# Layer-0 projection: building the seven-product weights inside the first projection, and later GpSimd sums for the second half in `project7`

A Trainium2 kernel in Tile, reviewed for correctness before it was run.

## The reference

~~~python
import numpy as np
import jax
import jax.numpy as jnp
def _softmax(x, axis=-1):
    return jax.nn.softmax(x, axis=axis)
def _gelu(x):
    return jax.nn.gelu(x, approximate=True)
def _silu(x):
    return jax.nn.silu(x)
def _sigmoid(x):
    return jax.nn.sigmoid(x)
def _layernorm(x, axis=-1, eps=1e-5):
    m = jnp.mean(x, axis=axis, keepdims=True)
    v = jnp.var(x, axis=axis, keepdims=True)
    return (x - m) / jnp.sqrt(v + eps)
def _scatter_add(tgt, idx, src, axis=0):
    return tgt.at[idx].add(src)
def _segment_sum(src, seg, n):
    return jax.ops.segment_sum(src, seg, n)
kernel_name = 'mk_conv_seq_d2_conv_nchw512_cebb35'
def setup_inputs(seed: int = 0):
    np.random.seed(seed)
    _w = jnp.asarray
    def _rec_inputs():
        import jax
        import jax.numpy as jnp
        _gk = jax.random.key(seed)
        x = -0.0002928 + 1 * jax.random.normal(jax.random.fold_in(_gk, 1), (8, 512, 32, 32), jnp.float32)
        return x
    x = _rec_inputs()
    def _L0_conv_setup():
        import jax, jax.numpy as jnp
        import numpy as np
        import math
        N_BITS = 8
        NUM_GROUPS = 32
        NUM_HEADS = 8
        EPS = 1e-05
        def fake_quant(x):
            levels = 2 ** N_BITS - 1
            xmin = jnp.minimum(x.min(), 0.0)
            xmax = jnp.maximum(x.max(), 0.0)
            scale = jnp.maximum((xmax - xmin) / levels, 1e-08)
            zp = jnp.round(-xmin / scale)
            xq = jnp.clip(jnp.round(x / scale) + zp, 0, levels)
            return (xq - zp) * scale
        def group_norm(x, w, b):
            B, C, T = x.shape
            xg = x.reshape(B, NUM_GROUPS, C // NUM_GROUPS, T)
            mean = xg.mean(axis=(2, 3), keepdims=True)
            var = xg.var(axis=(2, 3), keepdims=True)
            xg = (xg - mean) * jax.lax.rsqrt(var + EPS)
            return xg.reshape(B, C, T) * w[None, :, None] + b[None, :, None]
        key = jax.random.key(seed)
        ks = jax.random.split(key, 7)
        C = 512
        x = jax.random.normal(ks[0], (8, C, 32, 32), dtype=jnp.float32)
        gn_w = jnp.ones((C,), jnp.float32)
        gn_b = jnp.zeros((C,), jnp.float32)
        qkv_w = jax.random.normal(ks[1], (3 * C, C), jnp.float32) * (1.0 / math.sqrt(C))
        qkv_b = jax.random.normal(ks[2], (3 * C,), jnp.float32) * 0.01
        proj_w = jax.random.normal(ks[3], (C, C), jnp.float32) * (1.0 / math.sqrt(C))
        proj_b = jax.random.normal(ks[4], (C,), jnp.float32) * 0.01
        return {'x': x, 'gn_w': gn_w, 'gn_b': gn_b, 'qkv_w': qkv_w, 'qkv_b': qkv_b, 'proj_w': proj_w, 'proj_b': proj_b}
    _L0_conv_all = _L0_conv_setup()
    _L0_conv_in = {k: v for k, v in _L0_conv_all.items() if k in ('gn_w', 'gn_b', 'qkv_w', 'qkv_b', 'proj_w', 'proj_b', )}
    del _L0_conv_all
    def _L1_conv_setup():
        import jax, jax.numpy as jnp
        import numpy as np
        GROUPS = 32
        EPS = 1e-05
        def group_norm(x, w, b):
            B, C, H, W = x.shape
            g = x.reshape(B, GROUPS, C // GROUPS, H * W)
            mu = g.mean(axis=(2, 3), keepdims=True)
            var = g.var(axis=(2, 3), keepdims=True)
            g = (g - mu) * jax.lax.rsqrt(var + EPS)
            g = g.reshape(B, C, H, W)
            return g * w[None, :, None, None] + b[None, :, None, None]
        key = jax.random.key(seed)
        ks = jax.random.split(key, 6)
        B, C, H, W = (4, 512, 64, 64)
        s = 1.0 / np.sqrt(C)
        return {'x': jax.random.normal(ks[0], (B, C, H, W), dtype=jnp.float32), 'gn_w': jnp.ones((C,), dtype=jnp.float32), 'gn_b': jnp.zeros((C,), dtype=jnp.float32), 'wq': jax.random.normal(ks[1], (C, C), dtype=jnp.float32) * s, 'bq': jnp.zeros((C,), dtype=jnp.float32), 'wk': jax.random.normal(ks[2], (C, C), dtype=jnp.float32) * s, 'bk': jnp.zeros((C,), dtype=jnp.float32), 'wv': jax.random.normal(ks[3], (C, C), dtype=jnp.float32) * s, 'bv': jnp.zeros((C,), dtype=jnp.float32), 'wp': jax.random.normal(ks[4], (C, C), dtype=jnp.float32) * s, 'bp': jnp.zeros((C,), dtype=jnp.float32)}
    _L1_conv_all = _L1_conv_setup()
    _L1_conv_in = {k: v for k, v in _L1_conv_all.items() if k in ('gn_w', 'gn_b', 'wq', 'bq', 'wk', 'bk', 'wv', 'bv', 'wp', 'bp', )}
    del _L1_conv_all
    return {
        "x": x,
        "L0_conv_gn_w": _L0_conv_in["gn_w"],
        "L0_conv_gn_b": _L0_conv_in["gn_b"],
        "L0_conv_qkv_w": _L0_conv_in["qkv_w"],
        "L0_conv_qkv_b": _L0_conv_in["qkv_b"],
        "L0_conv_proj_w": _L0_conv_in["proj_w"],
        "L0_conv_proj_b": _L0_conv_in["proj_b"],
        "L1_conv_gn_w": _L1_conv_in["gn_w"],
        "L1_conv_gn_b": _L1_conv_in["gn_b"],
        "L1_conv_wq": _L1_conv_in["wq"],
        "L1_conv_bq": _L1_conv_in["bq"],
        "L1_conv_wk": _L1_conv_in["wk"],
        "L1_conv_bk": _L1_conv_in["bk"],
        "L1_conv_wv": _L1_conv_in["wv"],
        "L1_conv_bv": _L1_conv_in["bv"],
        "L1_conv_wp": _L1_conv_in["wp"],
        "L1_conv_bp": _L1_conv_in["bp"],
    }
def reference(x, L0_conv_gn_w, L0_conv_gn_b, L0_conv_qkv_w, L0_conv_qkv_b, L0_conv_proj_w, L0_conv_proj_b, L1_conv_gn_w, L1_conv_gn_b, L1_conv_wq, L1_conv_bq, L1_conv_wk, L1_conv_bk, L1_conv_wv, L1_conv_bv, L1_conv_wp, L1_conv_bp):
    import jax
    import jax.numpy as jnp
    def _L0_conv_ref(x, gn_w, gn_b, qkv_w, qkv_b, proj_w, proj_b):
        import jax, jax.numpy as jnp
        import numpy as np
        import math
        N_BITS = 8
        NUM_GROUPS = 32
        NUM_HEADS = 8
        EPS = 1e-05
        def fake_quant(x):
            levels = 2 ** N_BITS - 1
            xmin = jnp.minimum(x.min(), 0.0)
            xmax = jnp.maximum(x.max(), 0.0)
            scale = jnp.maximum((xmax - xmin) / levels, 1e-08)
            zp = jnp.round(-xmin / scale)
            xq = jnp.clip(jnp.round(x / scale) + zp, 0, levels)
            return (xq - zp) * scale
        def group_norm(x, w, b):
            B, C, T = x.shape
            xg = x.reshape(B, NUM_GROUPS, C // NUM_GROUPS, T)
            mean = xg.mean(axis=(2, 3), keepdims=True)
            var = xg.var(axis=(2, 3), keepdims=True)
            xg = (xg - mean) * jax.lax.rsqrt(var + EPS)
            return xg.reshape(B, C, T) * w[None, :, None] + b[None, :, None]
        b, c, *spatial = x.shape
        T = int(np.prod(spatial))
        xf = x.reshape(b, c, T)
        h = group_norm(xf, gn_w, gn_b)
        qkv = jnp.einsum('oc,bct->bot', qkv_w, h) + qkv_b[None, :, None]
        qkv = qkv.reshape(b * NUM_HEADS, -1, T)
        ch = qkv.shape[1] // 3
        q, k, v = jnp.split(qkv, 3, axis=1)
        q = fake_quant(q)
        k = fake_quant(k)
        v = fake_quant(v)
        scale = 1.0 / math.sqrt(math.sqrt(ch))
        w = jnp.einsum('bct,bcs->bts', q * scale, k * scale)
        w = jax.nn.softmax(w.astype(jnp.float32), axis=-1).astype(q.dtype)
        a = jnp.einsum('bts,bcs->bct', w, v)
        a = a.reshape(b, c, T)
        a = jnp.einsum('oc,bct->bot', proj_w, a) + proj_b[None, :, None]
        return (xf + a).reshape(b, c, *spatial)
    def _L1_conv_ref(x, gn_w, gn_b, wq, bq, wk, bk, wv, bv, wp, bp):
        import jax, jax.numpy as jnp
        import numpy as np
        GROUPS = 32
        EPS = 1e-05
        def group_norm(x, w, b):
            B, C, H, W = x.shape
            g = x.reshape(B, GROUPS, C // GROUPS, H * W)
            mu = g.mean(axis=(2, 3), keepdims=True)
            var = g.var(axis=(2, 3), keepdims=True)
            g = (g - mu) * jax.lax.rsqrt(var + EPS)
            g = g.reshape(B, C, H, W)
            return g * w[None, :, None, None] + b[None, :, None, None]
        B, C, H, W = x.shape
        h = group_norm(x, gn_w, gn_b)
        t = h.reshape(B, C, H * W).transpose(0, 2, 1)
        q = jnp.einsum('bnc,dc->bnd', t, wq) + bq
        k = jnp.einsum('bnc,dc->bnd', t, wk) + bk
        v = jnp.einsum('bnc,dc->bnd', t, wv) + bv
        scale = 1.0 / jnp.sqrt(jnp.asarray(C, dtype=x.dtype))
        qk = jnp.einsum('bnd,bmd->bnm', q, k) * scale
        attn = jax.nn.softmax(qk, axis=-1)
        out = jnp.einsum('bnm,bmd->bnd', attn, v)
        proj = jnp.einsum('bnc,dc->bnd', out, wp) + bp
        return x + proj.transpose(0, 2, 1).reshape(B, C, H, W)
    def _gn(v, G=32, eps=1e-5):
        B_, C_, H_, W_ = v.shape
        g = v.reshape(B_, G, C_ // G, H_, W_)
        m = jnp.mean(g, axis=(2, 3, 4), keepdims=True)
        s = jnp.var(g, axis=(2, 3, 4), keepdims=True)
        return ((g - m) / jnp.sqrt(s + eps)).reshape(v.shape)
    def _ln_c(v, eps=1e-6):
        m = jnp.mean(v, axis=1, keepdims=True)
        s = jnp.var(v, axis=1, keepdims=True)
        return (v - m) / jnp.sqrt(s + eps)
    def _ln_t(v, eps=1e-5):
        m = jnp.mean(v, axis=-1, keepdims=True)
        s = jnp.var(v, axis=-1, keepdims=True)
        return (v - m) / jnp.sqrt(s + eps)
    def _to_tokens(v):
        B_, C_, H_, W_ = v.shape
        return v.reshape(B_, C_, H_ * W_).transpose(0, 2, 1)
    def _from_tokens(t, like):
        B_, C_, H_, W_ = like.shape
        return t.transpose(0, 2, 1).reshape(B_, C_, H_, W_)
    x = _L0_conv_ref(x, L0_conv_gn_w, L0_conv_gn_b, L0_conv_qkv_w, L0_conv_qkv_b, L0_conv_proj_w, L0_conv_proj_b)
    x = _L1_conv_ref(x, L1_conv_gn_w, L1_conv_gn_b, L1_conv_wq, L1_conv_bq, L1_conv_wk, L1_conv_bk, L1_conv_wv, L1_conv_bv, L1_conv_wp, L1_conv_bp)
    return x
~~~

## The kernel before

This version passed the check below.

Parts that the change does not touch are left out, as marked.

~~~python
import math
from contextlib import ExitStack
import concourse.bass as bass
import concourse.tile as tile
from concourse import bass_isa, mybir
from concourse._compat import with_exitstack
from concourse.masks import make_identity
F32 = mybir.dt.float32
BF = mybir.dt.bfloat16
F16 = mybir.dt.float16
I32 = mybir.dt.int32
AF = mybir.ActivationFunctionType
ALU = mybir.AluOpType
AX = mybir.AxisListType
P = 128
B, C, HH, WW = 8, 512, 32, 32
T = HH * WW
CC = C // P
NT = T // P
NH = T // 512
HEADS = 8
PAIRS = HEADS // 2
CH = C // HEADS
GS = C // 32
EPS = 1e-5
LEVELS = 255.0
MAGIC = 1.5 * 2.0**23
SM1 = 1.0 / math.sqrt(C)
RS_LO, RS_HI = 1e-30, 1e20
RS0_LO, RS0_HI = 1.0 / 60000.0, 1.0 / 256.0
ALIKE = 8.0
LEAD = 2
IN_ORDER = mybir.DependencyInfo(mybir.DependencyClass.NoSync, mybir.DependencyReason.DATA)
V_GN0W, V_GN0B, V_PB0, V_GN1W, V_GN1B, V_BQ, V_BK, V_BP, V_BV, V_QKB = range(0, 40, 4)
V_HB = V_QKB + 2 * PAIRS
V_N = V_HB + HEADS
# ... lines 37 to 47 left out
):
    nc = tc.nc
    PSUM = bass.MemoryType.PSUM
    class InOrder:
# ... lines 52 to 55 left out
        def after(self, ins):
            tc.add_manual_dep(self.latest, ins.name, IN_ORDER, reason="order")
        def __getattr__(self, name):
            op = getattr(self.engine, name)
            def call(*args, **kw):
                ins = self.latest = op(*args, **kw).ins
                if InOrder.planned:
                    if name == "dma_start":
                        self.t = max(self.t, pe.t) + 0.5
                    if self.last is not None:
                        tc.add_manual_dep(ins, self.last.name, IN_ORDER, reason="order")
                    self.last = ins
            return call
        def do(self, cost, work, ready=None):
# ... lines 70 to 74 left out
            return self.t
        def later(self, name, cost, work, ready=0.0, within=30.0):
            if InOrder.planned:
                self.chores.append((name, cost, work, max(ready, pe.t), pe.t + within))
# ... lines 79 to 85 left out
        def fill(self, limit):
            if self is dve:
                act.fill(limit)
            while True:
# ... lines 90 to 102 left out
                self.begin(best[1])
        def settle(self, what, left=0):
            while True:
                at = [i for i, c in enumerate(self.chores) if c[0] == what]
# ... lines 107 to 109 left out
    dve, act, pe = InOrder(nc.vector), InOrder(nc.scalar), InOrder(nc.tensor)
    def elements(n):
        return 0.21 + n * 0.957e-3
    def chore():
# ... lines 114 to 118 left out
    const = ctx.enter_context(tc.tile_pool(name="const", bufs=1))
    small = ctx.enter_context(tc.tile_pool(name="small", bufs=4))
    dram = ctx.enter_context(tc.tile_pool(name="dram", bufs=1, space=bass.MemoryType.DRAM))
    vec = const.tile([P, V_N], F32, name="vec")
    act.dma_start(vec, vecs)
    ones = const.tile([P, P], F32, name="ones")
    dve.memset(ones, 1.0)
    fourth = const.tile([P, P], F32, name="fourth")
    nc.gpsimd.memset(fourth, 4.0 / P)
    ones16 = const.tile([P, P // 4], F16, name="ones16")
    nc.gpsimd.memset(ones16, 1.0)
    mhalf = const.tile([P, CC], F32, name="mhalf")
    nc.gpsimd.memset(mhalf, -0.5)
    nc.gpsimd.tensor_tensor(
        const.tile([P, 1], F32, name="first_pow"), fourth[:, 0:1], mhalf[:, 0:1], ALU.pow
    )
    gavg = const.tile([P, P], F32, name="gavg")
    dve.memset(gavg, 0.0)
    with tc.tile_pool(name="band", bufs=1) as band:
        low = band.tile([P, 32], F32, name="low")
        dve.memset(low[:, 0:GS], 1.0)
        dve.memset(low[:, GS:32], 0.0)
        low_t = band.tile([P, 32], F32, name="low_t")
# ... lines 142 to 147 left out
    def mm(ps, lhsT, rhs, **kw):
# ... lines 149 to 153 left out
        if last_mm[0] is not None:
            tc.add_manual_dep(ins, last_mm[0].name, IN_ORDER, reason="order")
        last_mm[0] = ins
    def stat_tiles(n, nm):
        return (
            small.tile([P, n, NH, 6], F32, tag=f"gst{n}", name=f"gst_{nm}"),
            small.tile([P, n, 2], F32, tag=f"gmv{n}", name=f"gmv_{nm}"),
# ... lines 161 to 165 left out
    ):
# ... lines 167 to 179 left out
        d = small.tile([P, n], F32, tag=f"gd{n}", name=f"gd_{nm}")
        mean = small.tile([P, n], F32, tag=f"gmean{n}", name=f"gmean_{nm}")
# ... lines 182 to 190 left out
        rstd = small.tile([P, n], F32, tag=f"grstd{n}", name=f"grstd_{nm}")
# ... lines 192 to 209 left out
    q_d = [[dram.tile([P, T], F32, tag=f"q{b}_{j}", name=f"q_d{b}_{j}") for j in range(PAIRS)]
           for b in range(B)]
    k_d = [[dram.tile([P, T], F32, tag=f"k{b}_{j}", name=f"k_d{b}_{j}") for j in range(PAIRS)]
           for b in range(B)]
    v_d = [dram.tile([P, NT, C], F32, tag=f"v{b}", name=f"v_d{b}") for b in range(B)]
    scl = const.tile([P, 3], F32, name="scl")
    rcp = const.tile([P, 3], F32, name="rcp")
    bhi = const.tile([P, 3], F32, name="bhi")
    esc = const.tile([P, 1], F32, name="esc")
    flag = const.tile([P, 1], I32, name="flag")
    with ExitStack() as fast:
        wts = fast.enter_context(tc.tile_pool(name="wts", bufs=1))
        def pair_ps(name):
            return ps_s.tile([P, 2, 512], F32, tag="s", name=name)
        def av_bank(name):
            return ps_v.tile([P, 512], F32, tag="v", name=name)
        def score_bank(name):
            return pair_ps(name)[:, 0, :]
        def bank(name):
            return ps_o.tile([P, 512], F32, tag="o", name=name)
        wa = wts.tile([P, 7, CC // 2, C // 2], F32, name="wa")
        gb = wts.tile([P, CC], F32, name="gb")
        ob = wts.tile([P, CC], F32, name="ob")
        raw_p = fast.enter_context(tc.tile_pool(name="raw", bufs=2))
        l1p = fast.enter_context(tc.tile_pool(name="l1p", bufs=1))
        wm_d = [dram.tile([P, 2, CC // 2, C // 2], F32, tag=f"wm{n}", name=f"wm_d{n}") for n in range(4)]
        x1_d = [[[dram.tile([P, 2, 512], F32, tag=f"x1_{b}_{r}_{hf}", name=f"x1_d{b}_{r}_{hf}")
                  for hf in range(NH)] for r in range(2)] for b in range(B)]
        NR0, NR1 = B * PAIRS * 16, B * NH * 4
        rcs = l1p.tile([P, NR0 + NR1], F32, name="rcs")
        N_MAX = PAIRS * B * NH
# ... lines 241 to 248 left out
        rs_d = [dram.tile([4, 512], F32, tag=f"rs{n}", name=f"rs_d{n}") for n in range(B * PAIRS)]
        rs1_d = [dram.tile([4, P], F32, tag=f"rs1{n}", name=f"rs1_d{n}") for n in range(B * NH)]
# ... lines 251 to 276 left out
        with tc.tile_pool(name="p1w", bufs=1) as p1w, tc.tile_pool(name="p1", bufs=3) as p1, tc.tile_pool(
            name="p1o", bufs=4
        ) as p1o, tc.tile_pool(name="ps_1", bufs=8, space=PSUM) as ps_1:
            def one(name):
                return ps_1.tile([P, 512], F32, tag="b", name=name)
            wqkv = p1w.tile([P, CC, 3 * C], F32, name="wqkv")
# ... lines 283 to 288 left out
            def load_folded(tag, ij):
                two = l1p.tile([P, 2, CC, C], F32, tag=tag, name=f"wn_{tag}")
# ... lines 291 to 293 left out
            def load_x(b):
                xs[b] = p1.tile([P, CC, T], F32, tag="x", name=f"x1_{b}")
                for cc in range(CC):
                    nc.sync.dma_start(xs[b][:, cc, :], x_v[b, :, cc, :])
                    if b == 0:
                        nc.sync.dma_start(wqkv[:, cc, 0:C], w_qkv[:, cc, 0:C])
            def norm(b, parts=1, fine=False):
                hs[b] = xt = xs.pop(b)
                n = CC // parts
# ... lines 303 to 311 left out
            room = l1p.tile([P, 6, 512], F32, tag="g", name="room")
# ... lines 313 to 317 left out
            ] + [room[:, 4:6, :]]
            def tt_behind(*args):
                dve.tensor_tensor(*args)
                dve.after(normed)
# ... lines 322 to 349 left out
            def token_sums(b):
                a, b_, c, d = quarters(b)
                cs[b] = t = l1p.tile(
# ... lines 353 to 370 left out
            def qk_block(b, j):
# ... lines 372 to 376 left out
                u = p1o.tile([P, 2, 512], F32, tag="u", bufs=2, name=f"u_{b}_{j}")
                u4 = p1o.tile([P, 512], F32, tag="u4", bufs=1, name=f"u4_{b}_{j}")
                q = p1o.tile([P, T], F32, tag="qk", name=f"q1_{b}_{j}")
                k = p1o.tile([P, T], F32, tag="qk", name=f"k1_{b}_{j}")
# ... lines 381 to 419 left out
            def v_block(b, n):
# ... lines 421 to 427 left out
                u = l1p.tile([P, 2, 2, C // 2], F32, tag="rs", name=f"uv_{b}_{n}")
                u4 = l1p.tile([P, 2, C // 2], F32, tag="rs1", name=f"uv4_{b}_{n}")
                v = [p1o.tile([P, 2, C], F32, tag="v2", bufs=3, name=f"v1_{b}_{n}_{i}")
# ... lines 431 to 471 left out
            vb = p1w.tile([P, 2, C], F32, name="vb")
# ... lines 473 to 475 left out
            gbb = l1p.tile([P, CC, 32], F32, tag="acc1", name="gbb")
            widen(gbb, vec[:, V_GN0B : V_GN0B + CC])
            qkb = p1w.tile([P, 2 * PAIRS], F32, name="qkb")
            def bias(i):
                by_channel, by_row = weigh(
                    one, p1o.tile([P, 512], F32, tag="u4", bufs=1, name=f"wsum_{i}"),
# ... lines 482 to 517 left out
            for t in (0, 1, PAIRS, PAIRS + 1):
# ... lines 519 to 533 left out
                qk = p1o.tile([P, T], F32, tag="qk", name=f"qk1_0_{t}")
# ... lines 535 to 554 left out
            TURNS = (0, 0, 2, 0, 0, 2, 0, 2, 0, 0, 2, 1, 1, 2, 1, 1, 2, 1, 2, 1, 1)
# ... lines 556 to 571 left out
        ext = const.tile([P, 6], F32, name="ext")
# ... lines 573 to 580 left out
        exa = const.tile([P, 6], F32, name="exa")
# ... lines 582 to 585 left out
        zp = const.tile([P, 3], F32, name="zp")
# ... lines 587 to 592 left out
        ps_s = fast.enter_context(tc.tile_pool(name="ps_s", bufs=2, space=PSUM))
        ps_v = fast.enter_context(tc.tile_pool(name="ps_v", bufs=2, space=PSUM))
        ps_o = fast.enter_context(tc.tile_pool(name="ps_o", bufs=2, space=PSUM))
        qkp = fast.enter_context(tc.tile_pool(name="qkp", bufs=2))
        ptp = fast.enter_context(tc.tile_pool(name="ptp", bufs=4))
        partp = fast.enter_context(tc.tile_pool(name="partp", bufs=6))
        aop = fast.enter_context(tc.tile_pool(name="aop", bufs=5))
        l2p = fast.enter_context(tc.tile_pool(name="l2p", bufs=1))
        xp = fast.enter_context(tc.tile_pool(name="xp", bufs=3))
        ptp1 = fast.enter_context(tc.tile_pool(name="ptp1", bufs=2))
        kept_u = l2p.tile([P, 3, 2, 256], F32, name="kept_u")
# ... lines 604 to 607 left out
        HALF = (slice(0, CH), slice(CH, P))
        QUAD = P // 4
# ... lines 610 to 618 left out
        def inverse(sm, rows, at, scratch, nm):
            act.do(0.27, lambda: act.copy(rows, sm))
            k = rows.shape[-1] // QUAD
            spread = small.tile([P, 16], F32, tag="spread", name=f"spread_{nm}")[:, 0:k]
# ... lines 623 to 634 left out
        def load_pair(b, j):
            nm = f"{b}_{j}"
            raws = []
            def fetch(i, src):
                if (b, j, i) == (0, 0, 2):
                    raw = aop.tile([P, NH, 512], F32, tag="ao", name="raw_first").rearrange(
                        "p h n -> p (h n)"
                    )
                else:
                    raw = raw_p.tile([P, T], F32, tag="raw", name=f"raw_{nm}_{i}")
# ... lines 645 to 652 left out
            qt = qkp.tile([P, T], BF, tag="q", name=f"q_{nm}")
            kt = qkp.tile([P, T], BF, tag="k", name=f"k_{nm}")
            vt = qkp.tile([P, NT, P], F16, tag="v", name=f"v_{nm}")
            todo = (qt, kt, vt.rearrange("p t d -> p (t d)"))
            if b == 0:
                vfs[j] = xp.tile([P, 2, 256], F32, tag="x", name=f"vf_{nm}")[:, :, 0:P]
# ... lines 659 to 675 left out
        def attention():
# ... lines 677 to 682 left out
            aside = l2p.tile([P, 3, NT // 2, 256], F32, tag="vsum", name="aside")
            def scores(u):
# ... lines 685 to 700 left out
                else:
                    pt = ptp.tile([P, 2, 512], F32, tag="p", name=f"pt_{nm}_{s}")
# ... lines 703 to 708 left out
            def split(u):
# ... lines 710 to 714 left out
                two = partp.tile([P, 2, 2, 512], F16, tag="two", name=f"two_{b}_{j}_{hf}_{s}")
# ... lines 716 to 771 left out
            def finish(b, j, hf):
                nm = f"{b}_{j}"
                if hf == 0:
                    settle("ao")
                    ao[b, j] = aop.tile([P, NH, 512], F32, tag="ao", name=f"ao_{nm}")
                    rss[b, j] = l1p.tile([P, NH, 512], F32, tag="rs", name=f"rs_{nm}")
# ... lines 778 to 784 left out
                apart = small.tile([P, 2, 16], F32, tag="apart", name=f"apart_{nm}")
# ... lines 786 to 794 left out
                def spread():
# ... lines 796 to 798 left out
                    nc.sync.dma_start(rs_d[n].rearrange("r (p k) -> (r p) k", k=16), r)
                    for i, r in enumerate(HALF):
                        nc.sync.dma_start(
                            rs[r], rs_d[n][2 * i : 2 * i + 2, :].partition_broadcast(CH)
                        )
                    dve.later("ao", elements(1100), divide, dve.t + 7.0, 20.0)
                dve.later("ao", 0.4, spread, pe.t + 5.0, 8.0)
            for u in (0, 2, 4):
                for i in (u, u + 1):
# ... lines 808 to 810 left out
            for u in range(0, len(units), 4):
                b, j, hf, s = units[u]
                if hf == 0 and s == 0:
                    n = b * PAIRS + j + 1
                    if n < B * PAIRS:
                        pairs[divmod(n, PAIRS)] = load_pair(*divmod(n, PAIRS))
                    settle("qv")
                def two(what, v):
                    if v < len(units):
# ... lines 820 to 849 left out
                yield 6.0 + (hf == NH - 1 and s == NT - 4), b + last
        xts, sums, wms, wps, mvs = {}, {}, {}, {}, {}
        def load_x2(b, dma):
            xts[b] = l1p.tile([P, CC, T], F32, tag="h", name=f"h2_{b}")
            for hf in range(NH):
                dma(xts[b][:, :, bass.ts(hf, 512)], x_v[b, :, :, bass.ts(hf, 512)])
        def load_wp(b, dma):
            wps[b] = l2p.tile([P, CC, C], F32, tag="sums", name=f"wp0_{b}")
            dma(wps[b], w_sq[WP0])
        wp_d = dram.tile([P, 7, CC // 2, C // 2], F32, name="wp_d")
        def make_wp(b):
            a11, a12, a21, a22 = (
                wps[b][:, 2 * k : 2 * k + 2, r * 256 : (r + 1) * 256]
                for r in range(2) for k in range(2)
            )
            s1, s2, s3 = (kept_u[:, i] for i in range(3))
            s4 = wp_last("made")
            tt(s1, a21, a22, ALU.add)
            tt(s2, s1, a11, ALU.subtract)
            tt(s3, a11, a21, ALU.subtract)
            tt(s4, a12, s2, ALU.subtract)
            for i, t in enumerate((a11, a12, s3, a22, s1, s2, s4)):
                nc.sync.dma_start(wp_d[:, i], t)
        def wp_last(nm):
            return l1p.tile([P, C], F32, tag="acc1", name=f"wp0_6_{nm}").rearrange(
                "p (k n) -> p k n", k=CC // 2
            )
        def load_wp7(b):
            six = l2p.tile([P, 6, CC // 2, C // 2], F32, tag="sums", name=f"wp0_{b}")
            act.dma_start(six, wp_d[:, 0:6])
            wps[b] = [six[:, i] for i in range(6)]
        def load_wp7_last(b):
            wps[b].append(wp_last(b))
            nc.sync.dma_start(wps[b][6], wp_d[:, 6])
        def wm_tiles(b):
            two = [
                ptp1.tile([P, 4, CC // 2, C // 2], F32, tag="p1", name=f"wm_{b}_{n}")
# ... lines 887 to 893 left out
        def project(b, bank=bank):
            settle("ao")
            st, mvs[b] = stat_tiles(CC, f"b{b}")
            wp0 = wps.pop(b)
            for hf in range(NH):
                for oc in range(CC):
                    ps = bank(f"pj_{b}_{hf}_{oc}")
                    for cc in range(CC):
                        mm(
                            ps, lhsT=wp0[:, cc, bass.ts(oc, P)], rhs=ao[b, cc][:, hf, :],
                            start=(cc == 0), stop=(cc == CC - 1),
                        )
# ... lines 906 to 911 left out
                    def stats(oc=oc, hf=hf, xx=xx):
                        dve.bn_stats(st[:, oc, hf, :], xx)
                        if hf == NH - 1:
                            aggregate(mvs[b], st, oc)
                    dve.do(elements(550), evict)
                    dve.later("pj", 0.62 + 0.2 * hf, stats, within=4.0)
                    chore()
                if hf + 1 < NH:
                    yield -1
            settle("pj")
            for k in [k for k in ao if k[0] == b]:
                del ao[k]
        tt = dve.tensor_tensor
        def project7(b, ts, u):
            settle("ao")
            st, mvs[b] = stat_tiles(CC, f"b{b}")
            a11, a12, s3, a22, s1, s2, s4 = wps.pop(b)
            banks = [0.0, 0.0]
            parts = []
            for hf in range(NH):
                b11, b12, b21, b22 = (
                    [ao[b, 2 * k + i][:, hf, c * 256 : (c + 1) * 256] for i in range(2)]
                    for k in range(2) for c in range(2)
                )
                t1, t2, t4 = ([t[:, i, :] for i in range(2)] for t in ts[hf])
                parts.append((b11, b12, b21, b22, t1, t2, t4))
                for n, (dst, x, y) in enumerate((
                    (t1, b12, b11), (t2, b22, t1), (b12, b22, b12), (t4, b21, t2)
                )):
                    for args in zip(dst, x, y):
                        if hf:
                            nc.gpsimd.tensor_tensor(*args, ALU.subtract)
                            continue
                        dve.later(
                            f"a{hf}", elements(256), lambda args=args: tt(*args, ALU.subtract),
                            within=1.0 + 1.5 * n,
                        )
            for hf in range(NH):
                if hf:
                    yield -1
                    settle("pj")
                b11, t3, b21, b22, t1, t2, t4 = parts[hf]
                whole_rows = []
                def part(row, col, hf=hf):
# ... lines 956 to 965 left out
                def store(row, col, hf=hf, part=part, rows=whole_rows):
# ... lines 967 to 972 left out
                    for oc in (2 * row, 2 * row + 1):
                        def stats(oc=oc):
                            xx = xts[b][:, oc, bass.ts(hf, 512)]
                            dve.bn_stats(st[:, oc, hf, :], xx)
                            if hf == NH - 1:
                                aggregate(mvs[b], st, oc)
                        dve.later("pj", 0.7 + 0.2 * hf, stats, within=4.0)
                def add(n, ps, part=part, store=store):
                    row, col = ((0, 0), (1, 0), (1, 1))[n]
                    there = dve.do(elements(512), lambda: tt(u[n], ps, u[n], ALU.add))
                    def put():
                        xx = part(row, col)
                        tt(xx, xx, u[n], ALU.add)
                        store(row, col)
                    dve.later("pj", elements(512), put, within=4.0)
                    return there
                def whole(ps, part=part, store=store):
                    xx = part(0, 1)
                    def put():
                        for t in range(2):
                            dve.scalar_tensor_tensor(
                                xx[:, t, :], ps[:, t, :], bias(t), xx[:, t, :], ALU.add, ALU.add
                            )
                    there = dve.do(2 * elements(256), put)
                    store(0, 1)
                    return there
                for step in seven(
                    f"pj_{b}_{hf}",
                    ((a11, b11), (a12, b21), (s2, t2), (s3, t3), (s1, t1), (s4, b22), (a22, t4)),
                    keep, whole, add, score_bank, banks,
                ):
                    if step in (2, 3, 5):
                        settle(f"a{hf}", {2: 4, 3: 2, 5: 0}[step])
                    chore()
            settle("pj")
            for k in [k for k in ao if k[0] == b]:
                del ao[k]
# ... lines 1010 to 1015 left out
        def norm1(b, bank=bank):
            def at(cc, hf):
                return xts[b][:, cc, bass.ts(hf, 512)]
            def put(hf, cost, work):
                if hf == 0:
                    dve.do(cost, work)
                else:
                    dve.later("h", cost, work, within=27.0)
            def put_sum(hf, i, work):
                if hf == 0:
                    dve.later("t4" if i == 3 else "t", elements(512), work, within=10.0 + 2.0 * i)
                else:
                    put(hf, elements(512), work)
            for n, _ in enumerate(norm_steps(
                at, at, V_GN1W, bank, f"b{b}", put=put, mv=mvs[b]
            )):
                if n == 2:
                    sums[b] = l2p.tile(
                        [P, 3, NH, CC // 2, 256], F32, tag="sums", name=f"sums2_{b}"
                    )
                    for hf in range(NH):
                        h11, h12, h21, h22 = quarters(b, hf)
                        t1, t2, t4 = (sums[b][:, i, hf] for i in range(3))
                        for i, args in enumerate((
                            (t1, h12, h11), (t2, h22, t1), (h12, h22, h12), (t4, h21, t2)
                        )):
                            put_sum(hf, i, lambda args=args: tt(*args, ALU.subtract))
                yield
        def inverse1(b, hf, acc):
            nm = f"l1_{b}_{hf}"
            sm = row_sums([acc[:, bass.ts(i, P)] for i in range(4)], score_bank, nm)
            rs = l1p.tile([P, 512], F32, tag="rs1", name=f"rs1_{b}_{hf}")
            n = b * NH + hf
            rest = inverse(sm, rs[:, 0:P], NR0 + n * 4, rs1_d[n], nm)
            def spread():
# ... lines 1051 to 1053 left out
                )
            dve.later("o", 0.25, spread, pe.t + 4.0, 5.0)
            return rs
        free = [0.0, 0.0]
        def seven(nm, pairs, keep, whole, add, bank=bank, free=free):
# ... lines 1059 to 1076 left out
            )
            for i, (n, ps, start, out, m) in enumerate(work):
                awaits(free[i % 2])
                product(n, ps, start)
                free[i % 2] = out(ps) if m is None else out(m, ps)
                yield i + 1
        def slots(gq):
            return [gq[:, i] for i in (0, 3, 1, 5, 4, 2, 6)]
        def a_block(b, hf, gq, u):
            h11, h3, h21, h22 = quarters(b, hf)
            t1, t2, t4 = (sums[b][:, i, hf] for i in range(3))
            a11, a12, s3, a22, s1, s2, s4 = (wa[:, i] for i in range(7))
            g11, g12, g21, g22, v1, v2, v4 = slots(gq)
            def biased(dst, ps, row):
                for t in range(2):
# ... lines 1092 to 1120 left out
        def from_tokens(nm, b, n, rights, whole, add):
# ... lines 1122 to 1126 left out
            if spare:
                two = [ptp.tile([P, 2, 512], F32, tag="p", name=f"kept_{nm}_{i}") for i in range(2)]
# ... lines 1129 to 1136 left out
            )
        def v_block2(b, n, vt):
            (w11, _), (w21, w22), (v1, v2), (v3, v4) = (
                [t[:, i] for i in range(2)] for t in wms[b]
# ... lines 1141 to 1151 left out
        def s_block(b, hf, n, gq, pts, gather):
            g11, v3, g21, g22, v1, v2, v4 = slots(gq)
            pts[n] = ptp1.tile([P, NT // 2, 512], F32, tag="p1", name=f"p2_{b}_{hf}_{n}")
# ... lines 1155 to 1173 left out
            )
        def o_run(b, hf, vt, vs, ps_, pts, acc, rx, between):
            a11, s3, a12, a22 = (
                vt[:, m * NT // 2 : (m + 1) * NT // 2, r * 256 : (r + 1) * 256]
# ... lines 1178 to 1190 left out
            def scale(c, col):
                w = rs[:, col * 256 : (col + 1) * 256].rearrange("p (o n) -> p o n", o=1)
                tt(*([c] + list(bass.broadcast_tensor_aps(c, w))), ALU.mult)
            def put(row, col, c):
                r = rx[row, col]
                for t in range(2):
# ... lines 1197 to 1258 left out
        def load_x1(b, hf, row, col, rx, pool=None):
            nm = f"x1_{b}_{hf}_{row}_{col}"
            if pool is None:
                t = xp.tile([P, 2, 256], F32, tag="x", name=nm)
            else:
                t = pool.tile([P, NH, 512], F32, tag="ao", name=nm)[:, 0, :].rearrange(
# ... lines 1265 to 1273 left out
        def layer1(b, steps):
# ... lines 1275 to 1278 left out
            vs = l2p.tile([P, 3, NT // 2, 256], F32, tag="vsum", name=f"vsum_{b}")
            def a_run(hf):
                u = [(kept_u if hf else vs)[:, i, 0:2] for i in range(3)]
                gq = l1p.tile([P, 7, CC // 2, 256], F32, tag="g", name=f"g_{b}_{hf}")
                yield from run(a_block(b, hf, gq, u), at=6 - hf)
                return gq
            gq = yield from a_run(0)
            settle_o()
            vt = l1p.tile([P, NT, C], F32, tag="v", name=f"v2_{b}")
            for ns in alike:
                if NH - 1 in ns:
                    settle("h")
                yield from run(*(v_block2(b, n, vt) for n in ns), at=5 - ns[0])
            del wms[b]
            s1, s2, s4 = (vs[:, i] for i in range(3))
            a11, a21, a12, a22 = (
                vt[:, m * NT // 2 : (m + 1) * NT // 2, r * 256 : (r + 1) * 256]
                for m in range(2) for r in range(2)
            )
            for args in (
                (s1, a21, a22, ALU.add), (s2, s1, a11, ALU.subtract),
                (a21, a11, a21, ALU.subtract), (s4, a12, s2, ALU.subtract),
            ):
                dve.later("v", elements(1024), lambda args=args: tt(*args), within=50.0)
            settle("g")
            ahead = None
            for hf in range(NH):
                last = hf == NH - 1
                if last:
                    gq = yield from a_run(1)
                rx = {}
                for row, col in ((0, 0), (1, 1), (1, 0)):
                    load_x1(b, hf, row, col, rx)
                acc = l1p.tile([P, 512], F32, tag="acc1", name=f"acc1_{b}_{hf}")
                pts, rows = {}, []
                def gather(pt, row, acc=acc, rows=rows):
                    for i in range(2):
                        rows.append(pt[:, 2 * row + i, :])
                        if len(rows) > 1:
                            two = rows[0] if len(rows) == 2 else acc, rows[-1]
                            dve.later(
                                "acc", elements(512), lambda two=two: tt(acc, *two, ALU.add), act.t,
                                7.0,
                            )
                ps_ = [
                    gq[:, i : i + 2].rearrange("p s k n -> p (s k) n") for i in (0, 2, 4)
                ]
                t1, t2, t4 = ps_
                for ns in alike:
                    yield from run(
                        *(s_block(b, hf, n, gq, pts, gather) for n in ns),
                        at=3 + 2 * hf - ns[0],
                    )
                    if ns[0] == 0:
                        (p11, p12) = (pts[0][:, :, c * 256 : (c + 1) * 256] for c in range(2))
                        dve.later(
                            "p", elements(1024),
                            lambda t1=t1, p11=p11, p12=p12: tt(t1, p12, p11, ALU.subtract),
                            act.t, 12.0,
                        )
                p21, p22 = (pts[1][:, :, c * 256 : (c + 1) * 256] for c in range(2))
                settle("p")
                def third(p12=p12, p22=p22):
                    settle("acc")
                    tt(p12, p22, p12, ALU.subtract)
                dve.later(
                    "p2", elements(1024), lambda t1=t1, t2=t2, p22=p22: tt(t2, p22, t1, ALU.subtract),
                    0.0, 0.5,
                )
                dve.later("p3", elements(1024), third, act.t, 9.0)
                dve.later(
                    "p4", elements(1024), lambda t4=t4, t2=t2, p21=p21: tt(t4, p21, t2, ALU.subtract),
                    act.t, 14.0,
                )
# ... lines 1353 to 1355 left out
                if done >= B:
                    load_x1(b, hf, 0, 1, rx, aop)
                settle("v")
                between = [lambda: iter((1,)), lambda: iter(()), lambda: iter(())]
                if b + 1 < B and last:
                    def first():
                        nonlocal ahead
                        yield -1
                        yield from project7(
                            b + 1,
                            ((vs[:, 1, 0:2], vs[:, 1, 2:4], gq[:, 2]),
                             (gq[:, 3], vt[:, 0:2, 256:512], vt[:, 2:4, 256:512])),
                            (pts[0][:, 0:2, 0:256], pts[0][:, 2:4, 0:256], pts[1][:, 0:2, 0:256]),
                        )
                        yield 2
# ... lines 1371 to 1375 left out
                    between = [first, more, more]
                yield from o_run(b, hf, vt, vs, ps_, pts, acc, rx, between)
            return ahead
        def fold():
# ... lines 1380 to 1384 left out
            row = l1p.tile([P, C], F32, tag="acc1", name="gn1_row")
            nc.sync.dma_start(row, vbias[2:3, :].partition_broadcast(P))
            wide = l1p.tile([P, 2, CC, 32], F32, tag="g", name="wide")
            room = l1p.tile([P, C], F32, tag="rs1", name="fold_room")
            def through(i):
                w, _, col = ((NQ1, NK1, V_BQ), (NV1, WP1, V_BV))[i]
                z = small.tile([P, CC], F32, tag="z", name=f"z{i}")
# ... lines 1392 to 1397 left out
                widen(wide[:, i], z)
            for i, (rows, lw, rw) in enumerate(((wa_rows, NQ1, NK1), (wm_rows, NV1, WP1))):
                through(i)
                for e in range(CC):
# ... lines 1402 to 1408 left out
                    yield 4.0
            for i, (dst, w) in enumerate(((gb, NK1), (ob, WP1))):
                by_channel, _ = weigh(
                    bank, room, lambda e, w=w: wn[w][:, e, :], wide[:, i], f"f{i}"
# ... lines 1413 to 1417 left out
                else:
                    dve.tensor_add(dst, tot, vec[:, V_BP : V_BP + CC])
            a11, a12, a21, a22, s1, s2, s4 = (wa[:, i] for i in range(7))
            tt(s1, a21, a22, ALU.add)
            tt(s2, s1, a11, ALU.subtract)
            tt(a21, a11, a21, ALU.subtract)
            tt(s4, a12, s2, ALU.subtract)
            (m11, m12), (m21, m22), (v1, v2), (v3, v4) = ([t[:, i] for i in range(2)] for t in wm)
            tt(v1, m11, m12, ALU.subtract)
# ... lines 1427 to 1431 left out
        def check_sums():
            bad = small.tile([P, 3], F32, tag="bad", name="bad")
            ge = raw_p.tile([P, T], F32, tag="raw", name="ge")[:, 0 : NR0 + NR1]
# ... lines 1435 to 1445 left out
            alls = small.tile([P, 3], F32, tag="alls", name="alls")
# ... lines 1447 to 1454 left out
        A_IMAGE = PAIRS * (NH * NT * 1.5 + 1.0)
        F_FOLD = 4.0 * 8 + 2.0
        F_FIRST = 4.0
# ... lines 1458 to 1460 left out
        def advance():
            nonlocal pos, done
            step = next(att, None)
            pos, done = (math.inf, B) if step is None else (pos + step[0], step[1])
        def others():
            steps = None
# ... lines 1467 to 1474 left out
            while pos < (folded - F_FIRST) * A_IMAGE / F_FOLD:
                advance()
        load_wp(0, nc.sync.dma_start)
        make_wp(0)
        load_x2(0, nc.sync.dma_start)
        while done < 1:
            advance()
# ... lines 1482 to 1497 left out
):
    nc = tc.nc
    PSUM = bass.MemoryType.PSUM
    const = ctx.enter_context(tc.tile_pool(name="gconst", bufs=1))
    small = ctx.enter_context(tc.tile_pool(name="gsmall", bufs=4))
    ps_s = ctx.enter_context(tc.tile_pool(name="gps_s", bufs=2, space=PSUM))
    ps_a = ctx.enter_context(tc.tile_pool(name="gps_a", bufs=4, space=PSUM))
    act = ctx.enter_context(tc.tile_pool(name="act", bufs=1))
    t4 = ctx.enter_context(tc.tile_pool(name="t4", bufs=5))
    rawp = ctx.enter_context(tc.tile_pool(name="graw", bufs=2))
    ptp = ctx.enter_context(tc.tile_pool(name="gptp", bufs=4))
    augp = ctx.enter_context(tc.tile_pool(name="aug", bufs=1))
    def big_ps(name):
        return ps_s.tile([P, T], F32, tag="s", name=name)
    def bank(name):
        return ps_a.tile([P, 512], F32, tag="a", name=name)
    ident = const.tile([P, P], F32, name="ident")
    make_identity(nc, ident)
    identb = const.tile([P, P], BF, name="identb")
    nc.vector.tensor_copy(identb, ident)
    vb1 = const.tile([P, C], F32, name="vb1")
    nc.sync.dma_start(vb1, vbias[1:2, :].partition_broadcast(P))
    wres = const.tile([P, 5, CC, C], F32, name="wres")
    for i in range(5):
        nc.sync.dma_start(wres[:, i, :, :], w_sq[i])
    qk_rcp = const.tile([P, 2], F32, name="qk_rcp")
    for i, src in enumerate((rcp, bhi)):
        nc.vector.tensor_copy(qk_rcp[0:CH, i : i + 1], src[0:CH, 0:1])
        nc.vector.tensor_copy(qk_rcp[CH:P, i : i + 1], src[CH:P, 1:2])
    NAUG = 2
    AUG = CH + 3
    q_aug = [augp.tile([AUG, T], BF, name=f"q_aug{i}") for i in range(NAUG)]
    k_aug = [augp.tile([AUG, T], BF, name=f"k_aug{i}") for i in range(NAUG)]
# ... lines 1531 to 1533 left out
    def quant_qk(g):
# ... lines 1535 to 1537 left out
        raw = rawp.tile([P, T], F32, tag="raw", name=f"grqk_{g}")
# ... lines 1539 to 1545 left out
        negm[g] = small.tile([P, NT], F32, tag="negm", name=f"negm_{g}")
# ... lines 1547 to 1558 left out
    def put_max(g):
        m = negm.pop(g)
        parts = small.tile([P, NT, 3], BF, tag="parts", name=f"parts_{g}")
        nc.vector.tensor_copy(parts[:, :, 0], m)
        nc.vector.tensor_sub(m, m, parts[:, :, 0])
        nc.vector.tensor_copy(parts[:, :, 1], m)
        nc.vector.tensor_sub(m, m, parts[:, :, 1])
# ... lines 1566 to 1578 left out
    def quant_v(b):
        vq[b] = act.tile([P, NT, HEADS, CH + 1], F32, tag="v", name=f"vq_{b}")
        nc.gpsimd.memset(vq[b][:, :, :, CH : CH + 1], 1.0)
        for t in range(0, NT, 2):
            raw = rawp.tile([P, 2, C], F32, tag="raw", name=f"grv_{b}_{t}")
# ... lines 1584 to 1590 left out
    def head(g, ao):
# ... lines 1592 to 1608 left out
        for s in range(NT):
# ... lines 1610 to 1618 left out
            pts[s] = ptp.tile([P, T], F32, tag="p", name=f"gpt_{g}_{s}")
# ... lines 1620 to 1627 left out
        un = t4.tile([P, T], F32, tag="t4", name=f"un_{g}")
        for hf in range(NH):
            nc.scalar.copy(un[0 : CH + 1, bass.ts(hf, 512)], av[hf][0 : CH + 1, :])
        sums = small.tile([P, NT], F32, tag="sums", name=f"sums_{g}")
        nc.sync.dma_start(sums, un[CH : CH + 1, :].rearrange("o (p j) -> o p j", j=NT))
        rs = small.tile([P, NT], F32, tag="rs", name=f"grs_{g}")
        nc.vector.reciprocal(rs, sums)
        nc.vector.tensor_scalar(rs, rs, scl[:, 2:3], None, ALU.mult)
        bc = t4.tile([P, T], F32, tag="t4", name=f"bc_{g}")
# ... lines 1637 to 1655 left out
    def layer1(b, xt):
        hn = act.tile([P, CC, T], F32, tag="ah", name=f"gh2_{b}")
# ... lines 1658 to 1666 left out
        qt = act.tile([P, CC, T], F32, tag="q", name=f"gq2_{b}")
        kt = act.tile([P, CC, T], F32, tag="k", name=f"gk2_{b}")
# ... lines 1669 to 1683 left out
        vt = act.tile([P, NT, C], F32, tag="v", name=f"gv2_{b}")
# ... lines 1685 to 1695 left out
        def softmax_rows(n):
# ... lines 1697 to 1706 left out
            nm = small.tile([P, 1], F32, tag="nm2", name=f"nm2_{b}_{n}")
            nc.vector.tensor_reduce(nm, ps, AX.X, ALU.max, negate=True)
            nc.vector.tensor_scalar(nm, nm, SM1, None, ALU.mult)
            pr = ptp.tile([P, T], F32, tag="p", name=f"gp2_{b}_{n}")
            sm = small.tile([P, 1], F32, tag="sm2", name=f"gsm2_{b}_{n}")
# ... lines 1712 to 1717 left out
        for hf in range(NH):
            pT = act.tile([P, NT, 512], F32, tag="ah", name=f"gpT_{b}_{hf}")
# ... lines 1720 to 1747 left out
    for b in range(B):
        quant_v(b)
        xt = act.tile([P, CC, T], F32, tag="x", name=f"gx2_{b}")
        nc.sync.dma_start(xt, x_v[b])
        ao = act.tile([P, CC, T], F32, tag="ah", name=f"gao_{b}")
# ... lines 1753 to 1757 left out
_INS = ["x", "w_qkv", "w_sq", "vecs", "vbias"]
_OUT = ((B, C, HH, WW), "float32")
# ... lines 1760 to 1785 left out
def kernel(**inputs):
# ... lines 1787 to 1794 left out
    for name in _INS:
        a = _np.ascontiguousarray(laid[name])
        arrays[f"in_{name}_dram"] = a
        args.append(nc.dram_tensor(f"in_{name}_dram", a.shape, _mybir.dt.from_np(a.dtype), kind="ExternalInput").ap())
    dt = _mybir.dt.from_np(_np.dtype(_OUT[1]))
    args.append(nc.dram_tensor("out_0_dram", _OUT[0], dt, kind="ExternalOutput").ap())
# ... lines 1801 to 1805 left out
~~~

## The change

The weight combinations for the seven-product projection are no longer built in one block before the first projection. `project(0)` queues them as Vector chores, to be done in gaps while the plain projection keeps the tensor engine busy. In `project7`, the GpSimd sums for the second half are issued after the third product of the first half instead of at the start. Their first operand moves into `vs[:, 1, 2:4]`, the first half's `t2`, so the dependency on that storage also holds GpSimd back until then.

~~~diff
--- before.py
+++ after.py
@@ -856,21 +856,24 @@
         def load_wp(b, dma):
             wps[b] = l2p.tile([P, CC, C], F32, tag="sums", name=f"wp0_{b}")
             dma(wps[b], w_sq[WP0])
         wp_d = dram.tile([P, 7, CC // 2, C // 2], F32, name="wp_d")
-        def make_wp(b):
+        def make_wp(w):
             a11, a12, a21, a22 = (
-                wps[b][:, 2 * k : 2 * k + 2, r * 256 : (r + 1) * 256]
+                w[:, 2 * k : 2 * k + 2, r * 256 : (r + 1) * 256]
                 for r in range(2) for k in range(2)
             )
             s1, s2, s3 = (kept_u[:, i] for i in range(3))
             s4 = wp_last("made")
-            tt(s1, a21, a22, ALU.add)
-            tt(s2, s1, a11, ALU.subtract)
-            tt(s3, a11, a21, ALU.subtract)
-            tt(s4, a12, s2, ALU.subtract)
-            for i, t in enumerate((a11, a12, s3, a22, s1, s2, s4)):
-                nc.sync.dma_start(wp_d[:, i], t)
+            for args in (
+                (s1, a21, a22, ALU.add), (s2, s1, a11, ALU.subtract),
+                (s3, a11, a21, ALU.subtract), (s4, a12, s2, ALU.subtract),
+            ):
+                dve.later("wp", elements(512), lambda args=args: tt(*args), within=20.0)
+            def put():
+                for i, t in enumerate((a11, a12, s3, a22, s1, s2, s4)):
+                    nc.sync.dma_start(wp_d[:, i], t)
+            dve.later("wp", 0.0, put, within=20.0)
         def wp_last(nm):
             return l1p.tile([P, C], F32, tag="acc1", name=f"wp0_6_{nm}").rearrange(
                 "p (k n) -> p k n", k=CC // 2
             )
@@ -894,8 +897,9 @@
         def project(b, bank=bank):
             settle("ao")
             st, mvs[b] = stat_tiles(CC, f"b{b}")
             wp0 = wps.pop(b)
+            make_wp(wp0)
             for hf in range(NH):
                 for oc in range(CC):
                     ps = bank(f"pj_{b}_{hf}_{oc}")
                     for cc in range(CC):
@@ -918,8 +922,9 @@
                     chore()
                 if hf + 1 < NH:
                     yield -1
             settle("pj")
+            settle("wp")
             for k in [k for k in ao if k[0] == b]:
                 del ao[k]
         tt = dve.tensor_tensor
         def project7(b, ts, u):
@@ -934,19 +939,22 @@
                     for k in range(2) for c in range(2)
                 )
                 t1, t2, t4 = ([t[:, i, :] for i in range(2)] for t in ts[hf])
                 parts.append((b11, b12, b21, b22, t1, t2, t4))
+            def sums_of(hf):
+                b11, b12, b21, b22, t1, t2, t4 = parts[hf]
                 for n, (dst, x, y) in enumerate((
                     (t1, b12, b11), (t2, b22, t1), (b12, b22, b12), (t4, b21, t2)
                 )):
                     for args in zip(dst, x, y):
                         if hf:
                             nc.gpsimd.tensor_tensor(*args, ALU.subtract)
-                            continue
-                        dve.later(
-                            f"a{hf}", elements(256), lambda args=args: tt(*args, ALU.subtract),
-                            within=1.0 + 1.5 * n,
-                        )
+                        else:
+                            dve.later(
+                                "a", elements(256), lambda args=args: tt(*args, ALU.subtract),
+                                within=1.0 + 1.5 * n,
+                            )
+            sums_of(0)
             for hf in range(NH):
                 if hf:
                     yield -1
                     settle("pj")
@@ -1001,9 +1009,11 @@
                     ((a11, b11), (a12, b21), (s2, t2), (s3, t3), (s1, t1), (s4, b22), (a22, t4)),
                     keep, whole, add, score_bank, banks,
                 ):
                     if step in (2, 3, 5):
-                        settle(f"a{hf}", {2: 4, 3: 2, 5: 0}[step])
+                        settle("a", {2: 4, 3: 2, 5: 0}[step])
+                    if (hf, step) == (0, 3):
+                        sums_of(1)
                     chore()
             settle("pj")
             for k in [k for k in ao if k[0] == b]:
                 del ao[k]
@@ -1363,9 +1373,9 @@
                         yield -1
                         yield from project7(
                             b + 1,
                             ((vs[:, 1, 0:2], vs[:, 1, 2:4], gq[:, 2]),
-                             (gq[:, 3], vt[:, 0:2, 256:512], vt[:, 2:4, 256:512])),
+                             (vs[:, 1, 2:4], gq[:, 3], vt[:, 0:2, 256:512])),
                             (pts[0][:, 0:2, 0:256], pts[0][:, 2:4, 0:256], pts[1][:, 0:2, 0:256]),
                         )
                         yield 2
                         ahead = norm1(b + 1, score_bank)
@@ -1474,9 +1484,8 @@
             folded += w
             while pos < (folded - F_FIRST) * A_IMAGE / F_FOLD:
                 advance()
         load_wp(0, nc.sync.dma_start)
-        make_wp(0)
         load_x2(0, nc.sync.dma_start)
         while done < 1:
             advance()
         for _ in range(LEAD):
~~~

## The check

The check is the build for the chip, then a run in the instruction-level simulator with its race detector on. The run must end, and the outputs must be finite and agree with the reference within bounds. The ways it can end:

A. it passes
B. a data race: two accesses to the same memory (SBUF, PSUM or DRAM) that nothing orders, a PSUM bank conflict among them
C. a semaphore race: a wait that different increments can meet, or an increment or clear that is not ordered with a wait and can change what the wait sees
D. deadlock or hang: instructions wait on each other for ever, whether the build finds the cycle, the simulator stops, or the run times out
E. NaN or inf turns up in an output or on the way
F. wrong values: finite, but they differ from the reference by more than the check allows
G. a read of memory that was never written or still holds another tile's data, or an access out of bounds
H. the build refuses the kernel: no space, an operand or instruction that the hardware rules do not allow, or a check of the builder such as low-precision accumulation
I. the chip stops the program with an error

## The review, before the run

**Moved weight sums.** `make_wp(wp0)` runs only in `project`. Later images use the seven-piece list from `load_wp7` and `load_wp7_last`, so it still runs once.
- Slices are `[P, 2, 256]` on both sides, as before.
- `settle("wp")` comes before `project` ends, so the writes to `wp_d` are traced before image 1 loads it. That load shares the one-slot tag `sums` with `wp0_0` and `sums2_0`, so it belongs after them.
- `kept_u` is next written by `v_block2` of layer 1, after the settle. Tile orders that write behind the DMAs.
- The `acc1` slot goes from the fold's tile to `wp0_6_made` and then to `acc1_0_0`. No visible use of the tag falls in between, and there is no cycle.
- The `put` chore costs 0.0 and must stay behind four chores of 0.70 µs. This relies on `fill` keeping order within a name, and that code is not shown. It is a small risk.

**Names and shapes in `project7`.** Only the first half queues `"a"` chores, so dropping the half index from the name is harmless. All `parts` are built before `sums_of` is called. The new `ts[1]` views are `[P, 2, 256]`. `vs`, `gq` and `vt` are not replaced until `layer1(b + 1)`.

**Storage shared by the two halves.** This is the place that deserves the least trust. `ts[0]` gives `t2 = vs[:, 1, 2:4]`, and `ts[1]` now gives the second half's `t1` the same bytes.

The first half reads `t2` in two places. One is the third product `(s2, t2)`. The other is the Vector sum `(t4, b21, t2)`. The trigger at step 3 covers only the product.

The first half queues eight chores, two each for `t1`, `t2`, `t3` and `t4`. The settle table is `{2: 4, 3: 2, 5: 0}`. At step 3 it explicitly allows two chores to remain, and those are the two `t4` subtractions. They are forced only at step 5. `sums_of(1)` runs right after the step-3 settle, and it calls `nc.gpsimd.tensor_tensor` at once.

If a `t4` chore is still queued, it is traced after the GpSimd write. Tile then makes it wait for that write, and it computes `b21 - t1'`, with `t1'` from the other half. Everything is ordered, so no race is reported. The value is simply wrong.

**Can spare time drain the chores first?** Each costs `elements(256)` = 0.455 µs, so eight take 3.64 µs. `later` sets their ready time no earlier than `pe.t`.

A product is four fp32 matmuls of 256 columns, estimated at 1.7 µs in all. After two products about 3.4 µs have passed, enough for seven chores at best. The Vector engine then probably takes the 0.70 µs `add`, while the third product's `keep` probably runs on the Scalar engine. The `chore()` of step 3 comes after `sums_of(1)`.

Pending `"o"` and `"pj"` chores make this tighter, and the pattern repeats for seven images. A look-ahead in `fill`, or a `keep` on Vector, could save it, but no visible line guarantees that.

**Size of the error.** Attention outputs are near 0.05, so `t4` is off by about 0.1. The product `(a22, t4)` then puts roughly 0.06 to 0.08 into one quadrant of the first half's projection, which goes straight into the residual. Output values are near 1. The fp32 matmuls and split fp16 operands suggest tight bounds.

**Other failures.** GpSimd waits for the third product, a late `t4` waits for GpSimd, and the seventh product waits for `t4`. That has no cycle. GpSimd touches SBUF only, and no PSUM use changes. Values stay finite, and nothing unwritten is read unless the zero-cost `put` overtakes its sums.

Chances: A 27%, B 2%, C 1%, D 4%, E 1%, F 59%, G 4%, H 2%, I 0%.

Forecast: F.

## The result

The version gave wrong values.

~~~text
output 0 (8, 512, 32, 32): relative error 2.277e-02 (under 2e-2 is asked for); farthest at (5, 489, 2, 23): -0.21045292913913727 for -0.5834903120994568
~~~

## The repair

A later version passed the same check. Against the failing version:

~~~diff
--- before.py
+++ after.py
@@ -1003,20 +1003,20 @@
                             )
                     there = dve.do(2 * elements(256), put)
                     store(0, 1)
                     return there
                 for step in seven(
                     f"pj_{b}_{hf}",
                     ((a11, b11), (a12, b21), (s2, t2), (s3, t3), (s1, t1), (s4, b22), (a22, t4)),
                     keep, whole, add, score_bank, banks,
                 ):
-                    if step in (2, 3, 5):
-                        settle("a", {2: 4, 3: 2, 5: 0}[step])
+                    if step in (2, 3):
+                        settle("a", {2: 4, 3: 0}[step])
                     if (hf, step) == (0, 3):
                         sums_of(1)
                     chore()
             settle("pj")
             for k in [k for k in ao if k[0] == b]:
                 del ao[k]
         K0, K1 = slice(0, CC // 2), slice(CC // 2, CC)
         def quarters(b, hf):
             return [
~~~

## Why

Two lines together cause the fault. The change gives the second half's `t1` the storage of the first half's `t2`: `ts[0]` has `vs[:, 1, 2:4]` in second place, and `ts[1]` is now `(vs[:, 1, 2:4], gq[:, 3], vt[:, 0:2, 256:512])`. And `sums_of(1)` issues its GpSimd subtractions at once at `(hf, step) == (0, 3)`.

The first half queues eight `"a"` chores, two each for `t1`, `t2`, `b12` (which becomes `t3`) and `t4`. The last pair computes `t4 = b21 - t2`. `settle("a", {2: 4, 3: 2, 5: 0}[step])` lets two chores remain at step 3, and these are that pair. They are forced only at step 5.

When they are still queued at step 3, the order is:
1. the third product, which reads `t2`, is traced;
2. GpSimd overwrites `vs[:, 1, 2:4]` with the second half's `b12 - b11`;
3. the two Vector chores are traced, and read that.

Dependencies follow the order of tracing, so the late read waits for the GpSimd write. Nothing is unordered, the race detector has nothing to report, and `t4` is finite but wrong.

Expanding the products, `t4` enters only one quadrant of the product: `a11*b11 + s2*t2 + s3*t3 + a22*t4 = a21*b11 + a22*b21`. That is output channels 256 to 511 and tokens 0 to 255 of the first half. The farthest point, `(5, 489, 2, 23)`, is token 2·32 + 23 = 87 and channel 489, in an image that `project7` handles. It fits, if channels are laid out in blocks of 128. The view `x_v` is not shown.

The size fits too. The quadrant is 1/8 of an image, in seven images of eight, so 7/64 of the output if all seven are affected. If the relative error is a root-mean-square ratio, 2.277e-02 / √(7/64) gives about 0.069 per affected element, for outputs near 1. The metric is not printed.

The repair's `3: 0` empties the queue before `sums_of(1)`, so both `t4` chores are traced before the overwrite. GpSimd is then ordered behind their reads. This cures the fault rather than hiding it. Dropping step 5 is only tidying: after step 3 no `"a"` chore is left, and the second half queues none. The repair touches nothing else, and it passed. The moved `make_wp`, the `"wp"` chores and the renaming of `f"a{hf}"` to `"a"` therefore do not by themselves make the check fail.

The evidence does not settle in which images the chores were late, nor whether one or both were.

## On a chip

It would do harm: the generated waits would keep the same wrong order, so `t4` would be computed from the other half's sums, and the chip would report no error. This rests on the code and on the order of tracing; no chip run is shown.

## The review in hindsight

The deciding step was to set the storage beside the queue: "The trigger at step 3 covers only the product", followed by "At step 3 it explicitly allows two chores to remain, and those are the two `t4` subtractions." It also said why the race detector would stay silent.

The weaker parts are the numbers around it. The matmul count follows from the shapes, but the time in "A product is four fp32 matmuls of 256 columns, estimated at 1.7 µs in all" comes from no line shown, and could not decide whether the chores drain in time.

"The fp32 matmuls and split fp16 operands suggest tight bounds" was a guess. The bound was 2e-2 and was missed by about 14 percent. The review's own 0.06 to 0.08, spread over 7/64 of the output, gives 0.020 to 0.026 as a root-mean-square ratio, right at the edge. The fault put a real error into the output, but the failure was closer than the review suggests.

## What to carry to other kernels

When a buffer is given a second use, list every reader of its first contents, including work that is queued and traced later, and check that all of it is emitted before the new writer is. Automatic ordering follows the traced order. A read emitted after the overwrite is properly synchronised, returns the wrong data, and trips no race detector. Where a drain allows a number of items to remain, work out which items those are and what they still read.
